# A change to a kernel

A Trainium2 kernel in Tile for eight cores. Each change is traced through the code before it is run; then its result is given, and at the end why.

## The inputs

From the reference program:

~~~python
kernel_name = 'mk_sandwich_d1_jaxref_r4_d6cbc8'
~~~

The reference program's inputs, by name, type and shape, before any split over the cores:

~~~text
L0_attn_x: bfloat16 [4, 1024, 256]
L0_attn_W_in: bfloat16 [512, 256]
L0_attn_conv_w: bfloat16 [256, 3]
L0_attn_W_x: bfloat16 [96, 256]
L0_attn_W_dt: bfloat16 [256, 64]
L0_attn_b_dt: bfloat16 [256]
L0_attn_A_log: bfloat16 [256, 16]
L0_attn_D_param: bfloat16 [256]
L0_attn_W_C: bfloat16 [256, 16]
L0_attn_W_out: bfloat16 [256, 256]
L0_ffn_gate_w: bfloat16 [8, 256]
L0_ffn_W1: bfloat16 [8, 256, 1024]
L0_ffn_b1: bfloat16 [8, 1024]
L0_ffn_W2: bfloat16 [8, 1024, 256]
L0_ffn_b2: bfloat16 [8, 256]
L0_ffn_sW1: bfloat16 [256, 1024]
L0_ffn_sb1: bfloat16 [1024]
L0_ffn_sW2: bfloat16 [1024, 256]
L0_ffn_sb2: bfloat16 [256]
~~~

## The kernel

This version passes the check below.

~~~python
from concourse import mybir
import concourse.bass as bass
from concourse.replica_groups import get_hbm_peer, logical_to_physical_core_id
from concourse.kernels.custom_comms.operand import get_peer_info
from concourse.libnrt import PhysicalAddress
F32 = mybir.dt.float32
BF = mybir.dt.bfloat16
ALU = mybir.AluOpType
AF = mybir.ActivationFunctionType
POOL = mybir.EngineType.Pool
ENG = mybir.EngineType
T, D, N, R, H, F, E = 1024, 256, 16, 64, 256, 1024, 8
L = 512
NCH = T // L
HL = L // 2
TB = HL // 128
KS = 3
C = 96
EPS = 1e-5
DTEPS = 1e-5
def input_shard_spec():
    return {
        "L0_attn_x": (("core_a", "core_b"), None, None),
        "L0_attn_W_dt": ("hbm", None),
        "L0_attn_b_dt": ("hbm",),
        "L0_attn_A_log": ("hbm", None),
        "L0_attn_D_param": ("hbm",),
        "L0_attn_W_C": ("hbm", None),
    }
def rank_pa(arm, r):
    base = arm.logical - arm.logical % 8
    phys = logical_to_physical_core_id(base + r, arm.node_id_4)
    return PhysicalAddress.from_phys(phys % 128, node_id=arm.node_id_4)
def kernel(tc, ins, outs):
    nc = tc.nc
    from contextlib import ExitStack
    with ExitStack() as ctx:
        _body(ctx, tc, nc, ins, outs)
def _body(ctx, tc, nc, ins, outs):
    I = lambda n: ins["L0_attn_" + n]
    G = lambda n: ins["L0_ffn_" + n]
    V, S, P_, PE = nc.vector, nc.scalar, nc.gpsimd, nc.tensor
    cst = ctx.enter_context(tc.sbuf_pool(name="cst", bufs=1))
    drm = ctx.enter_context(tc.tile_pool(name="drm", bufs=1, space=bass.MemoryType.DRAM))
    wk = ctx.enter_context(tc.sbuf_pool(name="wk", bufs=2))
    ps = ctx.enter_context(tc.psum_pool(name="ps", bufs=1))
    def psum(tag, shape, dt=F32):
        return ps.tile(shape, dt, name=tag, tag=tag, bufs={"w": 4, "bx": 2, "ss": 1, "acc": 1}[tag])
    spid = nc.sync.partition_id()
    sh = spid % 2
    x = I("x")[0]
    xt = wk.tile([128, 8, D], BF, name="xt", tag="p4", bufs=4)
    xv = x.rearrange("(j p) d -> p j d", p=128)
    nc.sync.dma_start(out=xt[:, 0:3], in_=xv[:, 0:3])
    nc.scalar.dma_start(out=xt[:, 3:5], in_=xv[:, 3:5])
    win = cst.tile([128, 4, D], BF, name="win")
    Win = I("W_in")
    cw = cst.tile([128, 2, 3], BF, name="cw")
    wxd = cst.tile([64, D], BF, name="wxd")
    wxb = cst.tile([16, D], BF, name="wxb")
    wxc = cst.tile([16, D], BF, name="wxc")
    wdt = cst.tile([128, R], BF, name="wdt")
    wc = cst.tile([128, N], BF, name="wc")
    vec = cst.tile([128, 2], BF, name="vec")
    alog = cst.tile([128, N], BF, name="alog")
    gw = cst.tile([8, H], BF, name="gw")
    nc.sync.dma_start(out=cw[:], in_=I("conv_w").rearrange("(k p) j -> p k j", p=128))
    nc.scalar.dma_start(out=win[:], in_=Win.rearrange("(k p) d -> p k d", p=128))
    wout = cst.tile([128, 2, D], BF, name="wout")
    nc.scalar.dma_start(out=wout[:], in_=I("W_out").rearrange("(k p) d -> p k d", p=128))
    nc.scalar.dma_start(out=alog[:], in_=I("A_log")[:, :])
    nc.sync.dma_start(out=wdt[:], in_=I("W_dt")[:, :])
    nc.sync.dma_start(out=wc[:], in_=I("W_C")[:, :])
    nc.sync.dma_start(out=wxd[:], in_=I("W_x")[0:64, :])
    nc.scalar.dma_start(out=wxb[:], in_=I("W_x")[64:80, :])
    nc.sync.dma_start(out=wxc[:], in_=I("W_x")[80:96, :])
    nc.sync.dma_start(out=xt[:, 5:8], in_=xv[:, 5:8])
    nc.sync.dma_start(out=gw[:], in_=G("gate_w")[:, :])
    with nc.allow_non_contiguous_dma(reason="per-partition vectors"):
        nc.sync.dma_start(out=vec[:, 0:1], in_=I("b_dt")[:].rearrange("(p o) -> p o", o=1))
        nc.sync.dma_start(out=vec[:, 1:2], in_=I("D_param")[:].rearrange("(p o) -> p o", o=1))
    xres = cst.tile([128, NCH, TB, D], BF, name="xres")
    for c in range(NCH):
        nc.sync.dma_start(
            out=xres[:, c],
            in_=x[bass.ds(sh * HL + c * L, HL), :].rearrange("(j p) d -> p j d", p=128))
    yr = cst.tile([128, NCH, HL], BF, name="yr")
    b1 = cst.tile([8, E, 128], BF, name="b1")
    nc.sync.dma_start(out=b1[:], in_=G("b1").rearrange("e (k f) -> k e f", k=8))
    sb1 = cst.tile([8, 128], BF, name="sb1")
    nc.sync.dma_start(out=sb1[:], in_=G("sb1").rearrange("(k f) -> k f", k=8))
    b2 = cst.tile([8, H], BF, name="b2")
    nc.sync.dma_start(out=b2[0:8], in_=G("b2")[:, :])
    sb2 = cst.tile([1, H], BF, name="sb2")
    nc.sync.dma_start(out=sb2[:], in_=G("sb2").rearrange("(o f) -> o f", o=1))
    sw1 = cst.tile([128, 2, F], BF, name="sw1")
    nc.sync.dma_start(out=sw1[:], in_=G("sW1").rearrange("(k p) f -> p k f", p=128))
    sw2 = cst.tile([128, 8, H], BF, name="sw2")
    nc.sync.dma_start(out=sw2[:], in_=G("sW2").rearrange("(k p) f -> p k f", p=128))
    wpd = drm.tile([NCH, 2 * E, HL], BF, name="wpd")
    big = drm.tile([NCH, 128, 8, TB, D], BF, name="big")
    w1 = cst.tile([128, E, 2, F], BF, name="w1")
    w2 = cst.tile([128, E, 8, H], BF, name="w2")
    def load_experts(es, after=None):
        for e in es:
            for dst, src in ((w1[:, e], G("W1")[e].rearrange("(k p) f -> p k f", p=128)),
                             (w2[:, e], G("W2")[e].rearrange("(k p) f -> p k f", p=128))):
                d = nc.sync.dma_start(out=dst, in_=src)
                if after is not None:
                    tc.add_manual_dep(d.ins, after.ins.name,
                                      mybir.DependencyInfo(mybir.DependencyClass.Sync, mybir.DependencyReason.DATA),
                                      reason="keeps the queues free for the exchange")
    load_experts(range(4))
    ident = cst.tile([128, 128], BF, name="ident")
    xnT = wk.tile([128, 2, T + 2], BF, name="xnT", tag="xnT", bufs=1)
    mhalf = cst.tile([128, 8], F32, name="mhalf")
    cmx = cst.tile([1, NCH], mybir.dt.int32, name="cmx")
    one1 = cst.tile([128, 1], F32, name="one1")
    zr = cst.tile([1, 128], BF, name="zr")
    tri = cst.tile([128, 128], BF, name="tri")
    ones = cst.tile([128, 128], BF, name="ones")
    io = cst.tile([128, C], F32, name="io")
    iop = cst.tile([128, 1], F32, name="iop")
    iob = cst.tile([128, C], BF, name="iob")
    sl = cst.tile([128, N], BF, name="sl")
    mv = cst.tile([128, 8, 2], F32, name="mv")
    rs = cst.tile([128, 8], F32, name="rs")
    cwf = cst.tile([128, 2, 3], F32, name="cwf")
    dg = cst.tile([128, 2, 3, 128], BF, name="dg")
    wcv = wk.tile([128, 2, 2, 3, 128], BF, name="wcv", tag="Pm", bufs=1)
    wdtT = cst.tile([64, 128], BF, name="wdtT")
    wcT = cst.tile([16, 128], BF, name="wcT")
    wbg = cst.tile([128, 48], BF, name="wbg")
    wbT = wbg[:, 0:32].rearrange("p (k n) -> p k n", k=2)
    gT = wbg[:, 32:48].rearrange("p (k n) -> p k n", k=2)
    wdc = cst.tile([128, 2, 2, 128], BF, name="wdc")
    vecf = cst.tile([128, 2], F32, name="vecf")
    xs = cst.tile([128, 2, T], BF, name="xs")
    sp = cst.tile([128, T], F32, name="sp")
    sz = cst.tile([128, NCH, TB, D], BF, name="sz")
    wzT = cst.tile([128, 2, D], BF, name="wzT")
    woT = cst.tile([128, 2, D], BF, name="woT")
    gsn = cst.tile([128, 8], F32, name="gsn")
    bT = cst.tile([128, 72], F32, name="bT")
    sb1T = bT[:, 64:72]
    def ln_stats(in_ap, mv_ap):
        st = wk.tile([128, 6], F32, name="st", tag="st", bufs=8)
        V.bn_stats(out=st[:], in_=in_ap)
        V.bn_aggr(out=mv_ap, in_=st[:])
    def rstd(out_ap, var_ap, eps=EPS):
        w = out_ap.shape[1]
        ve = wk.tile([128, 8], F32, name="ve", tag="ve", bufs=4)
        P_.tensor_scalar(out=ve[:, 0:w], in0=var_ap, scalar1=eps, scalar2=None, op0=ALU.add)
        P_.tensor_tensor(out=out_ap, in0=ve[:, 0:w], in1=mhalf[:, 0:w], op=ALU.pow)
    def attn_xn(lo_, hi_):
        for j in range(lo_, hi_):
            V.tensor_scalar(out=xt[:, j], in0=xt[:, j], scalar1=mv[:, j, 0:1], scalar2=rs[:, j:j + 1],
                            op0=ALU.subtract, op1=ALU.mult)
    def attn_tr(lo_, hi_, copy=None):
        j = lo_
        while j < hi_:
            w = min(2, hi_ - j)
            pt = psum("w", [128, 2, 256])
            for hb in range(2):
                for i in range(w):
                    PE.matmul(pt[:, hb, i * 128:(i + 1) * 128], xt[:, j + i, hb * 128:(hb + 1) * 128], ident[:],
                              start=True, stop=True)
            (copy or S.copy)(xnT[:, :, 1 + j * 128:1 + (j + w) * 128], pt[:, :, 0:w * 128])
            j += w
    na = cst.tile([128, N], F32, name="na")
    nab = cst.tile([128, N], F32, name="nab")
    def xs_mm(pt, t0, w, k, lo_=0, hi_=6):
        for i in range(lo_, hi_):
            hb, j = i // 3, i % 3
            PE.matmul(pt, wcv[:, hb, k, j], xnT[:, hb, t0 + j:t0 + j + w], start=i == 0, stop=i == 5)
    def tanh_(pt, w=512):
        e_ = wk.tile([128, 512], F32, name="sil", tag="f2k", bufs=4)
        S.activation(e_[:, 0:w], pt, AF.Tanh)
        return e_[:, 0:w]
    def silu_mult(out, pt, e_):
        V.scalar_tensor_tensor(out=out, in0=e_, scalar=1.0, in1=pt, op0=ALU.add, op1=ALU.mult)
    def dt_mm(t0, w):
        pt = psum("w", [128, 512])
        for k in range(2):
            PE.matmul(pt[:, 0:w], wdc[:, k, 0], xs[:, k, t0:t0 + w], start=k == 0, stop=k == 1)
        return pt
    def sp_in(pt, w):
        m = wk.tile([128, 512], F32, name="spm", tag="f2k", bufs=4)
        V.tensor_scalar(out=m[:, 0:w], in0=pt[:, 0:w], scalar1=vecf[:, 0:1], scalar2=40.0, op0=ALU.add, op1=ALU.min)
        return m
    def sp_exp(m, w):
        S.activation(m[:, 0:w], m[:, 0:w], AF.Exp)
    def sp_ln(m, w):
        S.activation(m[:, 0:w], m[:, 0:w], AF.Ln, bias=one1[:])
    def sp_out(pt, m, t0, w):
        V.scalar_tensor_tensor(out=sp[:, t0:t0 + w], in0=pt[:, 0:w], scalar=vecf[:, 0:1], in1=m[:, 0:w], op0=ALU.add, op1=ALU.max)
    def tr_weight(src, dst, sc):
        pt = psum("w", [128, 512])
        for hb in range(2):
            for k in range(2):
                PE.matmul(pt[:, hb * 256 + k * 128:hb * 256 + (k + 1) * 128], src(k, hb), ident[:], start=True, stop=True)
        S.activation(dst[:], pt[:].rearrange("p (h e) -> p h e", h=2), AF.Copy, scale=sc)
    def z_mm(c):
        pt = psum("acc" if c else "w", [128, 512])
        for tb in range(TB):
            for hb in range(2):
                PE.matmul(pt[:, tb * 256:(tb + 1) * 256],
                          xnT[:, hb, bass.ds(ph * HL + (1 + c * L + tb * 128), 128)],
                          wzT[:, hb], start=hb == 0, stop=hb == 1)
        return pt
    out_v = outs[0].rearrange("b (c h j p) d -> p b h c j d", c=NCH, h=2, p=128)
    out_w = outs[0].rearrange("b (c q p) d -> p b c q d", c=NCH, p=128)
    Ans = {}
    Us = {}
    G_ = [(0, n, 0, L // 2) for n in range(KS)] + [(0, n, L // 2, L) for n in range(KS)]
    G_ += [(0, n, 0, L) for n in range(KS, N)]
    S1 = len(G_)
    G_ += [(1, n, 0, L) for n in range(N)]
    def exps(lo_, hi_):
        for s in range(lo_, hi_):
            c, n, a, b = G_[s]
            if a == 0:
                Ans[c, n] = wk.tile([128, L], F32, name="An", tag="An", bufs=16)
            S.activation(Ans[c, n][:, a:b], sp[:, c * L + a:c * L + b], AF.Exp, bias=nab[:, n:n + 1], scale=na[:, n:n + 1])
    def prep_b(c, a=0, b=L):
        pt = psum("w", [128, 512])
        for q in range(a // 128, b // 128):
            for k in range(2):
                PE.matmul(pt[:, q * 16:(q + 1) * 16], xs[:, k, c * L + q * 128:c * L + (q + 1) * 128], wbT[:, k],
                          start=k == 0, stop=k == 1)
        return pt
    def prep_b2(c, pt, a=0, b=L):
        if a == 0:
            Us[c, "bt"] = wk.tile([128, L // 128, N], BF, name="bt", tag="bt", bufs=2)
        Us[c, "btq"] = b
        q0, q1 = a // 128, b // 128
        V.tensor_copy(Us[c, "bt"][:, q0:q1], pt[:, q0 * 16:q1 * 16].rearrange("p (q n) -> p q n", n=N))
    def prep_u(c, a=0, b=L, ev=None):
        if a == 0:
            Us[c, "u"] = wk.tile([128, L], BF, name="u", tag="u", bufs=1)
            Us[c, "uT"] = wk.tile([128, L // 128, 128], BF, name="uT", tag="uT", bufs=2)
        u, uT = Us[c, "u"], Us[c, "uT"]
        V.scalar_tensor_tensor(out=u[:, a:b], in0=sp[:, c * L + a:c * L + b], scalar=DTEPS,
                               in1=xs[:, bass.ds(vh, 1), c * L + a:c * L + b].rearrange("p o t -> p (o t)"),
                               op0=ALU.add, op1=ALU.mult)
        pt = psum("w", [128, 512])
        for q in range(a // 128, b // 128):
            PE.matmul(pt[:, q * 128:(q + 1) * 128], u[:, q * 128:(q + 1) * 128], ident[:], start=True, stop=True)
        (ev or S.copy)(uT[:, a // 128:b // 128], pt[:, a:b].rearrange("p (q d) -> p q d", d=128))
    def prep_c(c):
        pt = psum("w", [128, 512])
        for k in range(2):
            PE.matmul(pt[:], wdc[:, k, 1], xs[:, k, c * L:(c + 1) * L], start=k == 0, stop=k == 1)
        cb = wk.tile([128, L], BF, name="cb", tag="cb", bufs=2)
        S.copy(cb[:], pt[:])
        Us[c, "cb"] = cb
    def diag(s):
        if ("dg", s) in Us or s >= len(G_):
            return
        c, n, a, b = G_[s]
        q0, q1 = a // 128, b // 128
        dgb = Us["dg", s] = wk.tile([128, L // 128, 128], BF, name="dgb", tag="dgb", bufs=4)
        P_.affine_select(out=dgb[:, q0:q1], in_=Us[c, "bt"][:, q0:q1, n:n + 1].to_broadcast([128, q1 - q0, 128]),
                         compare_op=ALU.is_equal, fill=0.0, base=0,
                         pattern=[[0, q1 - q0], [-1, 128]], channel_multiplier=1)
    def heat(pt, k):
        for _ in range(k):
            PE.matmul(pt[:], ident[:], xnT[:, 0, 0:512], start=True, stop=True)
    def bx_mm(s, hot=None):
        diag(s)
        c, n, a, b = G_[s]
        bx = Us["bx", s] = psum("bx", [128, L])
        heat(bx, 1 if hot is None else hot)
        for q in range(a // 128, b // 128):
            PE.matmul(bx[:, q * 128:(q + 1) * 128], Us[c, "uT"][:, q], Us["dg", s][:, q], start=True, stop=True)
    def ss_zero(ss):
        PE.matmul(ss[:], zr[:], ones[0:1, 0:1].to_broadcast([1, L]), start=True, stop=False)
    def scan_pe(s, ss, hot=None):
        c, n, a, b = G_[s]
        def acc():
            PE.matmul(ss[:, a:b], ident[:], Us.pop(("sn", s))[:, a:b], start=c == 1 and n == 0, stop=n == N - 1)
        if n == N - 1:
            acc()
        if s + 2 < len(G_):
            bx_mm(s + 2, hot)
        if n < N - 1:
            acc()
    def scan_dve(s):
        c, n, a, b = G_[s]
        sn = Us["sn", s] = wk.tile([128, L], BF, name="sn", tag="sn", bufs=3)
        Us["last"] = V.tensor_tensor_scan(out=sn[:, a:b], data0=Ans[c, n][:, a:b], data1=Us["bx", s][:, a:b],
                             initial=0.0 if c == 0 and a == 0 else sl[:, n:n + 1], op0=ALU.mult, op1=ALU.add)
        if c + 1 < NCH and b < L:
            P_.tensor_copy(sl[:, n:n + 1], sn[:, b - 1:b])
        if s + 3 < len(G_) and Us.get((G_[s + 3][0], "btq"), 0) >= G_[s + 3][3]:
            diag(s + 3)
        if c + 1 < NCH and b == L:
            P_.tensor_copy(sl[:, n:n + 1], sn[:, b - 1:b])
    def scan_y(c, ss):
        cb = Us[c, "cb"]
        y = wk.tile([128, 2, HL], BF, name="y", tag="y", bufs=2)
        for i, hh in ((0, 1 - vh), (1, vh)):
            t1 = wk.tile([128, HL], F32, name="t1", tag="f2k", bufs=4)
            V.tensor_tensor(out=t1[:], in0=ss[:, bass.ds(hh * HL, HL)], in1=cb[:, bass.ds(hh * HL, HL)], op=ALU.mult)
            V.scalar_tensor_tensor(out=y[:, i], in0=xs[:, bass.ds(vh, 1), bass.ds(hh * HL + c * L, HL)].rearrange("p o t -> p (o t)"),
                                   scalar=vecf[:, 1:2], in1=t1[:], op0=ALU.mult, op1=ALU.add)
            yield y
    def route(c, y, st):
        x1 = wk.tile([128, TB, H], F32, name="x1", tag="x1", bufs=2)
        hi = wk.tile([128, TB, H], BF, name="hi", tag="hi", bufs=2)
        xh = wk.tile([128, TB, H], BF, name="xh", tag="xh", bufs=1)
        lo = wk.tile([128, TB, H], BF, name="lo", tag="lo", bufs=1)
        gt = wk.tile([128, TB, H], F32, name="gt", tag="f2k", bufs=4)
        mv1 = wk.tile([128, 2, TB, 2], F32, name="mv1", tag="mv1", bufs=2)
        rs1 = wk.tile([128, 2, TB], F32, name="rs1", tag="rs1", bufs=2)
        pt = psum("w", [128, 512])
        if c == 0:
            heat(pt, 4)
        for tb in range(TB):
            PE.matmul(pt[:, tb * 256:(tb + 1) * 256], y[:, 1, tb * 128:(tb + 1) * 128], woT[:, bass.ds(ph, 1)].rearrange("p o d -> p (o d)"), start=True, stop=False)
            PE.matmul(pt[:, tb * 256:(tb + 1) * 256], yr[:, c, tb * 128:(tb + 1) * 128], woT[:, bass.ds(1 - ph, 1)].rearrange("p o d -> p (o d)"), start=False, stop=True)
        yield "proj"
        V.tensor_tensor(out=gt[:], in0=pt[:].rearrange("p (j d) -> p j d", j=TB), in1=sz[:, c], op=ALU.mult)
        for tb in range(TB):
            ln_stats(gt[:, tb], mv1[:, 0, tb])
        rstd(rs1[:, 0], mv1[:, 0, :, 1])
        yield "ln1"
        for tb in range(TB):
            V.tensor_scalar(out=gt[:, tb], in0=gt[:, tb], scalar1=mv1[:, 0, tb, 0:1], scalar2=rs1[:, 0, tb:tb + 1],
                            op0=ALU.subtract, op1=ALU.mult)
        V.tensor_tensor(out=xh[:], in0=gt[:], in1=xres[:, c], op=ALU.add)
        V.tensor_tensor(out=x1[:], in0=gt[:], in1=xres[:, c], op=ALU.add)
        xT = wk.tile([128, 2, 2, HL], BF, name="xT", tag="xT", bufs=1)
        def transp(src, dst, hot=0):
            pt = psum("w", [128, 512])
            if c == 0:
                heat(pt, hot)
            for hb in range(2):
                for tb in range(TB):
                    o = hb * HL + tb * 128
                    PE.matmul(pt[:, o:o + 128], src[:, tb, hb * 128:(hb + 1) * 128], ident[:], start=True, stop=True)
            S.copy(dst, pt[:].rearrange("p (k t) -> p k t", k=2))
        transp(xh, xT[:, 0], 6)
        V.tensor_tensor(out=lo[:], in0=x1[:], in1=xh[:], op=ALU.subtract)
        yield "xh"
        transp(lo, xT[:, 1], 1)
        for tb in range(TB):
            ln_stats(x1[:, tb], mv1[:, 1, tb])
        rstd(rs1[:, 1], mv1[:, 1, :, 1])
        yield "lo"
        pl = psum("w", [128, 512])
        for tb in range(TB):
            i = 0
            for src in range(2):
                for hb in range(2):
                    PE.matmul(pl[:, tb * 8:(tb + 1) * 8], xT[:, src, hb, tb * 128:(tb + 1) * 128], gT[:, hb],
                              start=i == 0, stop=i == 3)
                    i += 1
        lg = wk.tile([128, TB, E], F32, name="lg", tag="lg", bufs=2)
        for tb in range(TB):
            V.scalar_tensor_tensor(out=lg[:, tb], in0=gsn[:], scalar=mv1[:, 1, tb, 0:1], in1=pl[:, tb * 8:(tb + 1) * 8],
                                   op0=ALU.mult, op1=ALU.add)
        m8 = wk.tile([128, TB, 8], F32, name="m8", tag="m8", bufs=2)
        i8 = wk.tile([128, TB, 8], mybir.dt.uint16, name="i8", tag="i8", bufs=2)
        for tb in range(TB):
            V.max(out=m8[:, tb], in_=lg[:, tb])
            V.max_index(out=i8[:, tb], in_max=m8[:, tb], in_values=lg[:, tb])
        mk = wk.tile([128, 2, TB, E], F32, name="mk", tag="mk", bufs=2)
        mb = wk.tile([128, TB, E], BF, name="mb", tag="mb", bufs=2)
        V.tensor_tensor(out=mk[:], in0=io[:, 0:8].unsqueeze(1).unsqueeze(1).to_broadcast([128, 2, TB, E]),
                        in1=i8[:, :, 0:2].rearrange("p j k -> p k j").unsqueeze(3).to_broadcast([128, 2, TB, E]), op=ALU.is_equal)
        V.tensor_tensor(out=mb[:], in0=mk[:, 0], in1=mk[:, 1], op=ALU.add)
        yield "mb"
        pp = psum("w", [128, 512])
        if c == 0:
            heat(pp, 1)
        for tb in range(TB):
            PE.matmul(pp[:, tb * 8:(tb + 1) * 8], tri[:], mb[:, tb], start=True, stop=tb == 0)
            for q in range(tb):
                PE.matmul(pp[:, tb * 8:(tb + 1) * 8], ones[:], mb[:, q], start=False, stop=q == tb - 1)
        for tb in range(TB):
            PE.matmul(pp[:, TB * 8:TB * 8 + 8], ones[:], mb[:, tb], start=tb == 0, stop=tb == TB - 1)
        for tb in range(TB):
            V.tensor_scalar(out=hi[:, tb], in0=x1[:, tb], scalar1=mv1[:, 1, tb, 0:1], scalar2=rs1[:, 1, tb:tb + 1],
                            op0=ALU.subtract, op1=ALU.mult)
        hT = wk.tile([128, 2, HL], BF, name="hT", tag="hT", bufs=2)
        transp(hi, hT[:], 0)
        st["hT"] = hT
        big_ = wk.tile([128, TB, E], F32, name="big_", tag="big_", bufs=2)
        V.tensor_scalar(out=big_[:], in0=mb[:], scalar1=-1024.0, scalar2=1024.0, op0=ALU.mult, op1=ALU.add)
        pos = wk.tile([128, TB, E], F32, name="pos", tag="pos", bufs=2)
        V.tensor_tensor(out=pos[:], in0=pp[:, 0:TB * 8].rearrange("p (j e) -> p j e", e=E), in1=big_[:], op=ALU.add)
        Pm = wk.tile([128, TB, E, C], BF, name="Pm", tag="Pm", bufs=1)
        wp = wk.tile([128, TB, 2, E], BF, name="wp", tag="wp", bufs=2)
        wtb, posb = wp[:, :, 0], wp[:, :, 1]
        V.tensor_copy(posb, pos[:])
        for hf in range(2):
            V.tensor_tensor(
                out=Pm[:, :, 4 * hf:4 * hf + 4], in0=iob[:].unsqueeze(1).unsqueeze(1).to_broadcast([128, TB, 4, C]),
                in1=posb[:, :, 4 * hf:4 * hf + 4].unsqueeze(3).to_broadcast([128, TB, 4, C]), op=ALU.is_equal)
        V.tensor_reduce(out=cmx[:, c:c + 1], in_=pp[0:1, TB * 8:TB * 8 + 8], op=ALU.max, axis=mybir.AxisListType.X)
        df = wk.tile([128, TB], F32, name="df", tag="df", bufs=2)
        V.tensor_tensor(out=df[:], in0=m8[:, :, 0], in1=m8[:, :, 1], op=ALU.subtract)
        V.tensor_tensor(out=df[:], in0=df[:], in1=rs1[:, 1], op=ALU.mult)
        th = wk.tile([128, TB], F32, name="th", tag="th", bufs=2)
        S.activation(th[:], df[:], AF.Tanh, scale=0.5)
        yield "th"
        wa = wk.tile([128, TB, 2], F32, name="wa", tag="wa", bufs=2)
        V.tensor_scalar(out=wa[:, :, 0], in0=th[:], scalar1=0.5, scalar2=0.5, op0=ALU.mult, op1=ALU.add)
        V.tensor_scalar(out=wa[:, :, 1], in0=th[:], scalar1=-0.5, scalar2=0.5, op0=ALU.mult, op1=ALU.add)
        for tb in range(TB):
            V.tensor_scalar(out=mk[:, 0, tb], in0=mk[:, 0, tb], scalar1=wa[:, tb, 0:1], scalar2=None, op0=ALU.mult)
            V.scalar_tensor_tensor(out=wtb[:, tb], in0=mk[:, 1, tb], scalar=wa[:, tb, 1:2], in1=mk[:, 0, tb],
                                   op0=ALU.mult, op1=ALU.add)
        yield "pm"
        xg = wk.tile([128, 2, E, C], BF, name="xg", tag="xg", bufs=2)
        for hf in range(2):
            for hb in range(2):
                pt = psum("w", [128, 512])
                if c == 0 and hf == 0 and hb == 0:
                    heat(pt, 4)
                for tb in range(TB):
                    PE.matmul(pt[:, 0:4 * C], hi[:, tb, hb * 128:(hb + 1) * 128], Pm[:, tb, 4 * hf:4 * hf + 4],
                              start=tb == 0, stop=tb == TB - 1)
                (V.tensor_copy if hb and c else S.copy)(xg[:, hb, 4 * hf:4 * hf + 4], pt[:, 0:4 * C].rearrange("p (e c) -> p e c", e=4))
        wT = wk.tile([2 * E, HL], BF, name="wT", tag="wT", bufs=2)
        pt = psum("w", [128, 512])
        for tb in range(TB):
            PE.matmul(pt[0:2 * E, tb * 128:(tb + 1) * 128], wp[:, tb].rearrange("p k e -> p (k e)"), ident[:], start=True, stop=True)
        S.copy(wT[:], pt[0:2 * E, 0:HL])
        nc.sync.dma_start(out=wpd[c], in_=wT[:])
        pwb = [wk.tile([C, 2, 4, HL], BF, name="pwb", tag="p4", bufs=4) for _ in range(2)]
        for hf in range(2):
            src = wpd[c].rearrange("(k e) t -> k e t", k=2)[:, 4 * hf:4 * hf + 4].rearrange("k e t -> k (e t)")
            nc.sync.dma_start(out=pwb[hf][:].rearrange("p k e t -> p k (e t)"),
                              in_=src.unsqueeze(0).to_broadcast([C, 2, 4 * HL]))
        st.update(x1=x1, xg=xg, Pm=Pm, hi=hi, posb=posb, wtb=wtb, wtT=wT, pwb=pwb)
        yield "xg"
    def shared_units(c, st):
        u = []
        st["sg"] = sg = {}
        def w1u(f2):
            if f2 == 0:
                sg["t"] = wk.tile([128, 8, HL], BF, name="sg", tag="p4", bufs=4)
            pt = psum("w", [128, 512])
            for f in range(2):
                fb = 2 * f2 + f
                for hb in range(2):
                    PE.matmul(pt[:, f * HL:(f + 1) * HL], sw1[:, hb, fb * 128:(fb + 1) * 128], st["hT"][:, hb],
                              start=hb == 0, stop=hb == 1)
            for f in range(2):
                fb = 2 * f2 + f
                S.activation(sg["t"][:, fb], pt[:, f * HL:(f + 1) * HL], AF.Gelu, bias=sb1T[:, fb:fb + 1])
        def w2u(tb, fh):
            if tb == 0 and fh == 0:
                st["accp"] = psum("ss" if c else "acc", [128, TB, H])
                PE.matmul(st["accp"][:], ones[0:1, :], sb2[:].unsqueeze(1).to_broadcast([1, TB, H]), start=True, stop=False)
            for fb in range(4 * fh, 4 * fh + 4):
                PE.matmul(st["accp"][:, tb], sg["t"][:, fb, tb * 128:(tb + 1) * 128], sw2[:, fb], start=False, stop=False)
        return ([(0.55, lambda f2=f2: w1u(f2)) for f2 in range(4)], [(0.55, lambda tb=tb, fh=fh: w2u(tb, fh)) for tb in range(TB) for fh in range(2)])
    def expert_units(c, st):
        hgs, yss = {}, {}
        def b2m():
            for tb in range(TB):
                PE.matmul(st["accp"][:, tb], st["wtT"][0:E, tb * 128:(tb + 1) * 128], b2[:], start=False, stop=False)
        def smu(e):
            if e == 0:
                st["Sm"] = wk.tile([C, E, HL], BF, name="Sm", tag="p4", bufs=4)
            V.scalar_tensor_tensor(out=st["Sm"][:, e], in0=st["pwb"][e // 4][:, 1, e % 4], scalar=iop[0:C, 0:1], in1=st["pwb"][e // 4][:, 0, e % 4],
                                   op0=ALU.is_equal, op1=ALU.mult)
        def A(e, f4):
            if f4 == 0:
                hgs[e] = wk.tile([128, 8, C], BF, name="hg", tag="hg", bufs=2)
            hg = hgs[e]
            pt = psum("w", [128, 512])
            pb = c == 0 and e < 2
            if pb:
                PE.matmul(pt[:, 0:4 * C], b1[:, e], ident[0:8, 4 * f4:4 * f4 + 4].unsqueeze(2).to_broadcast([8, 4, C]),
                          start=True, stop=False)
            for f in range(4):
                fb = 4 * f4 + f
                for hb in range(2):
                    PE.matmul(pt[:, f * C:(f + 1) * C], w1[:, e, hb, fb * 128:(fb + 1) * 128], st["xg"][:, hb, e],
                              start=hb == 0 and not pb, stop=hb == 1 and (f == 3 or not pb))
            if pb:
                S.activation(hg[:, 4 * f4:4 * f4 + 4], pt[:, 0:4 * C].rearrange("p (f c) -> p f c", f=4), AF.Gelu)
                return
            if c == 0:
                for f in range(4):
                    q = e * 8 + 4 * f4 + f
                    S.activation(hg[:, 4 * f4 + f], pt[:, f * C:(f + 1) * C], AF.Gelu, bias=bT[:, q:q + 1])
                return
            hp = wk.tile([128, 4, C], F32, name="hp", tag="f2k", bufs=4)
            V.tensor_tensor(out=hp[:], in0=pt[:, 0:4 * C].rearrange("p (f c) -> p f c", f=4), op=ALU.add,
                            in1=bT[:, e * 8 + 4 * f4:e * 8 + 4 * f4 + 4].unsqueeze(2).to_broadcast([128, 4, C]))
            S.activation(hg[:, 4 * f4:4 * f4 + 4], hp[:], AF.Gelu)
        pys = {}
        def B0(e):
            py = pys[e] = psum("w", [128, 512])
            for fb in range(4):
                PE.matmul(py[0:C, 0:H], hgs[e][:, fb], w2[:, e, fb], start=fb == 0, stop=False)
        def B(e):
            py = pys[e]
            for fb in range(4, 8):
                PE.matmul(py[0:C, 0:H], hgs[e][:, fb], w2[:, e, fb], start=False, stop=fb == 7)
            ys = yss[e] = wk.tile([C, H], BF, name="ys", tag="ys", bufs=2)
            S.copy(ys[:], py[0:C, 0:H])
        def Dm(e):
            for tb in range(TB):
                PE.matmul(st["accp"][:, tb], st["Sm"][:, e, tb * 128:(tb + 1) * 128], yss[e][:], start=False,
                          stop=e == E - 1 and tb == TB - 1)
        u = {}
        for e in range(E):
            u["A%d0" % e] = (0.45, lambda e=e: A(e, 0))
            u["A%d1" % e] = (0.45, lambda e=e: A(e, 1))
            u["b%d" % e] = (0.55, lambda e=e: B0(e))
            u["B%d" % e] = (0.55, lambda e=e: B(e))
            u["D%d" % e] = (0.3, lambda e=e: Dm(e))
            u["S%d" % e] = (0, lambda e=e: smu(e))
        u["b"] = (0.2, b2m)
        return u
    class Fill:
        def __init__(self):
            self.q = []
        def __call__(self, us):
            while self.q and us > 0.2:
                cost, fn = self.q.pop(0)
                fn()
                us -= cost
            return us
    def overflow(cnt, st):
        with tc.If(cnt > C, preferred_fallthrough_block=False):
            overflow_chunk(st)
    def overflow_chunk(st):
        with tc.For_i(0, E) as e:
            posr = wk.tile([128, TB], BF, name="posr", tag="posr", bufs=1)
            V.tensor_copy(posr[:].unsqueeze(2), st["posb"][:, :, bass.ds(e, 1)])
            with tc.For_i(1, -(-HL // C)) as r_:
                V.tensor_scalar(out=posr[:], in0=posr[:], scalar1=float(-C), scalar2=None, op0=ALU.add)
                Pr = wk.tile([128, TB, C], BF, name="Pr", tag="lo", bufs=1)
                V.tensor_tensor(out=Pr[:], in0=iob[:].unsqueeze(1).to_broadcast([128, TB, C]),
                                in1=posr[:].unsqueeze(2).to_broadcast([128, TB, C]), op=ALU.is_equal)
                pt = psum("w", [128, 512])
                for hb in range(2):
                    for tb in range(TB):
                        PE.matmul(pt[:, hb * C:(hb + 1) * C], st["hi"][:, tb, hb * 128:(hb + 1) * 128], Pr[:, tb],
                                  start=tb == 0, stop=tb == TB - 1)
                xr = wk.tile([128, 2, C], BF, name="xr", tag="xr", bufs=1)
                V.tensor_copy(xr[:], pt[:, 0:2 * C].rearrange("p (k c) -> p k c", k=2))
                pt = psum("w", [128, 512])
                for tb in range(TB):
                    PE.matmul(pt[0:C, tb * 128:(tb + 1) * 128], Pr[:, tb], ident[:], start=True, stop=True)
                for tb in range(TB):
                    PE.matmul(pt[0:C, HL:HL + 8], Pr[:, tb], st["wtb"][:, tb], start=tb == 0, stop=tb == TB - 1)
                Sr = wk.tile([C, HL], BF, name="Sr", tag="xh", bufs=1)
                wr = wk.tile([C, 8], F32, name="wr", tag="wr", bufs=1)
                V.tensor_copy(Sr[:], pt[0:C, 0:HL])
                V.tensor_copy(wr[:], pt[0:C, HL:HL + 8])
                wr1 = wk.tile([C, 1], F32, name="wr1", tag="wr1", bufs=1)
                V.tensor_copy(wr1[:], wr[:, bass.ds(e, 1)])
                hg = wk.tile([128, 8, C], BF, name="hgo", tag="hgo", bufs=1)
                for f4 in range(2):
                    pt = psum("w", [128, 512])
                    PE.matmul(pt[:, 0:4 * C], b1[:, bass.ds(e, 1)].rearrange("p o f -> p (o f)"),
                              ident[0:8, 4 * f4:4 * f4 + 4].unsqueeze(2).to_broadcast([8, 4, C]), start=True, stop=False)
                    for f in range(4):
                        fb = 4 * f4 + f
                        for hb in range(2):
                            PE.matmul(pt[:, f * C:(f + 1) * C],
                                      w1[:, bass.ds(e, 1), hb, fb * 128:(fb + 1) * 128].rearrange("p o f -> p (o f)"),
                                      xr[:, hb], start=False, stop=hb == 1 and f == 3)
                    S.activation(hg[:, 4 * f4:4 * f4 + 4], pt[:, 0:4 * C].rearrange("p (f c) -> p f c", f=4), AF.Gelu)
                py = psum("w", [128, 512])
                for fb in range(8):
                    PE.matmul(py[0:C, 0:H], hg[:, fb], w2[:, bass.ds(e, 1), fb].rearrange("p o f -> p (o f)"),
                              start=fb == 0, stop=fb == 7)
                ys = wk.tile([C, H], BF, name="yso", tag="u", bufs=1)
                S.activation(ys[:], py[0:C, 0:H], AF.Copy, scale=wr1[:])
                for tb in range(TB):
                    PE.matmul(st["accp"][:, tb], Sr[:, tb * 128:(tb + 1) * 128], ys[:], start=False, stop=False)
    def final(c, st):
        x1, acc = st["x1"], [st["accp"][:, tb] for tb in range(TB)]
        mv2 = wk.tile([128, TB, 2], F32, name="mv2", tag="mv2", bufs=2)
        rs2 = wk.tile([128, TB], F32, name="rs2", tag="rs2", bufs=2)
        ob = wk.tile([128, TB, H], BF, name="ob", tag="ob", bufs=2)
        of = wk.tile([128, TB, H], F32, name="of", tag="f2k", bufs=4)
        st["ob"] = ob
        for tb in range(TB):
            ln_stats(acc[tb], mv2[:, tb])
        rstd(rs2[:], mv2[:, :, 1])
        yield
        for tb in range(TB):
            V.tensor_scalar(out=of[:, tb], in0=acc[tb], scalar1=mv2[:, tb, 0:1], scalar2=rs2[:, tb:tb + 1],
                            op0=ALU.subtract, op1=ALU.mult)
            V.tensor_tensor(out=ob[:, tb], in0=of[:, tb], in1=x1[:, tb], op=ALU.add)
    def exchange(cc, send_y, send_o):
        for arm in tc.SwitchCoreId([POOL], n=128):
            r = arm.logical % 8
            h = r & 1
            if send_y is not None:
                c, y = send_y
                p = get_hbm_peer(arm.pa)
                cc.remote_dma(yr[:, c], y[:, 0], remote_sem=cc.sems[c], pid=p.peer_pid,
                              routing_id=p.peer_routing_id, dma_engine_mask=p.peer_dma_mask)
            if send_o is not None:
                c, ob = send_o
                sem = cc.sems[NCH + c]
                if r != 0:
                    p = get_peer_info(arm.pa, rank_pa(arm, 0))
                    cc.remote_dma(big[c, :, r], ob[:], remote_sem=sem, pid=p.peer_pid,
                                  routing_id=p.peer_routing_id, dma_engine_mask=p.peer_dma_mask)
                else:
                    tot = sum(bin(get_peer_info(rank_pa(arm, q), arm.pa).peer_dma_mask).count("1") for q in range(1, 8))
                    cc.wait_inc(sem, tot, acquire=[big[c, :, 1:]])
        if send_y is not None:
            cc.wait_inc(cc.sems[send_y[0]], 16, acquire=[yr[:, send_y[0]]])
    def final_last(c, st):
        x1, acc = st["x1"], [st["accp"][:, tb] for tb in range(TB)]
        mv2 = wk.tile([128, TB, 2], F32, name="mv2", tag="mv2", bufs=2)
        rs2 = wk.tile([128, TB], F32, name="rs2", tag="rs2", bufs=2)
        nb = wk.tile([128, 1], F32, name="nb", tag="nb", bufs=1)
        ob = st["ob"] = wk.tile([128, TB, H], BF, name="ob", tag="ob", bufs=2)
        of = wk.tile([128, TB, H], F32, name="of", tag="f2k", bufs=4)
        ln_stats(acc[0], mv2[:, 0])
        rstd(rs2[:, 0:1], mv2[:, 0:1, 1])
        ln_stats(acc[1], mv2[:, 1])
        rstd(rs2[:, 1:2], mv2[:, 1:2, 1])
        V.tensor_scalar(out=of[:, 0], in0=acc[0], scalar1=mv2[:, 0, 0:1], scalar2=rs2[:, 0:1], op0=ALU.subtract, op1=ALU.mult)
        V.tensor_tensor(out=ob[:, 0], in0=of[:, 0], in1=x1[:, 0], op=ALU.add)
        V.scalar_tensor_tensor(out=nb[:], in0=mv2[:, 1, 0:1], scalar=-1.0, in1=rs2[:, 1:2], op0=ALU.mult, op1=ALU.mult)
        S.activation(of[:, 1], acc[1], AF.Identity, bias=nb[:], scale=rs2[:, 1:2])
        yield
        V.tensor_tensor(out=ob[:, 1], in0=of[:, 1], in1=x1[:, 1], op=ALU.add)
    def send_block(cc, c, ob, tb):
        for arm in tc.SwitchCoreId([POOL], n=128):
            r = arm.logical % 8
            sem = cc.sems[NCH + c + tb]
            if r != 0:
                p = get_peer_info(arm.pa, rank_pa(arm, 0))
                cc.remote_dma(big[c, :, r, tb], ob[:, tb], remote_sem=sem, pid=p.peer_pid,
                              routing_id=p.peer_routing_id, dma_engine_mask=p.peer_dma_mask)
            else:
                tot = sum(bin(get_peer_info(rank_pa(arm, q), arm.pa).peer_dma_mask).count("1") for q in range(1, 8))
                cc.wait_inc(sem, tot, acquire=[big[c, :, 1:, tb]])
    def store_own(c, ob, tb):
        o = outs[0].rearrange("b (c h j p) d -> c j p b h d", c=NCH, h=2, p=128)[c, tb]
        with tc.If(spid == 0):
            nc.sync.dma_start(out=o[:, 0, 0], in_=ob[:, tb])
    def store_block(c, tb):
        o = outs[0].rearrange("b (c h j p) d -> c j p b h d", c=NCH, h=2, p=128)[c, tb]
        v = big[c, :, :, tb].rearrange("p (b h) d -> p b h d", h=2)
        with tc.If(spid == 0):
            nc.sync.dma_start(out=o[:, :, 1], in_=v[:, :, 1])
            nc.sync.dma_start(out=o[:, 1:4, 0], in_=v[:, 1:4, 0])
    def store(c, ob):
        o = outs[0].rearrange("b (c q p) d -> c p b q d", c=NCH, p=128)[c]
        with tc.If(spid == 0):
            nc.sync.dma_start(out=o[:, 0, 0:TB], in_=ob[:])
            nc.sync.dma_start(out=o[:, 0, TB:], in_=big[c, :, 1])
            for b in range(1, 4):
                nc.sync.dma_start(out=o[:, b], in_=big[c, :, 2 * b:2 * b + 2].rearrange("p h j d -> p (h j) d"))
    with tc.manual_schedule(engines={ENG.PE, ENG.Activation, ENG.DVE, ENG.Pool}):
        warm = wk.tile([128, 512], BF, name="warm", tag="y", bufs=2)
        V.memset(warm[:], 0.5)
        vh = nc.vector.partition_id() % 2
        ph = nc.tensor.partition_id() % 2
        wps = psum("acc", [128, 512])
        def warmup(k):
            for i in range(k):
                PE.matmul(wps[:], warm[:, 0:128], warm[:], start=True, stop=True)
        warmup(8)
        P_.memset(ident[:], 1.0)
        P_.affine_select(out=ident[:], in_=ident[:], compare_op=ALU.is_equal, fill=0.0, base=0,
                         pattern=[[-1, 128]], channel_multiplier=1)
        P_.memset(xnT[:, :, 0:1], 0.0)
        P_.memset(xnT[:, :, T + 1:T + 2], 0.0)
        P_.memset(mhalf[:], -0.5)
        P_.memset(one1[:], 1.0)
        P_.memset(zr[:], 0.0)
        P_.memset(ones[:], 1.0)
        P_.memset(tri[:], 1.0)
        P_.affine_select(out=tri[:], in_=tri[:], compare_op=ALU.is_gt, fill=0.0, base=0,
                         pattern=[[1, 128]], channel_multiplier=-1)
        P_.iota(io[:], [[1, C]], base=0, channel_multiplier=0, allow_small_or_imprecise_dtypes=True)
        P_.tensor_copy(iob[:], io[:])
        P_.iota(iop[:], [[0, 1]], base=0, channel_multiplier=1, allow_small_or_imprecise_dtypes=True)
        S.preload_act_table_set("exp_and_others")
        S.activation(na[:], alog[:], AF.Exp)
        for j in range(3):
            ln_stats(xt[:, j], mv[:, j])
        rstd(rs[:, 0:3], mv[:, 0:3, 1])
        for j in range(3, 5):
            ln_stats(xt[:, j], mv[:, j])
        rstd(rs[:, 3:5], mv[:, 3:5, 1])
        V.tensor_copy(cwf[:], cw[:])
        def wconv(k):
            for j in range(3):
                V.tensor_scalar(out=dg[:, k, j], in0=ident[:], scalar1=cwf[:, k, j:j + 1], scalar2=0.5, op0=ALU.mult, op1=ALU.mult)
        def wconv_mm(k):
            for hb in range(2):
                pt = psum("w", [128, 512])
                PE.matmul(pt[:, 0:384], win[:, k, hb * 128:(hb + 1) * 128], dg[:, k], start=True, stop=True)
                S.copy(wcv[:, hb, k], pt[:, 0:384].rearrange("p (j e) -> p j e", j=3))
        wconv(0)
        attn_xn(0, 3)
        wconv(1)
        attn_xn(3, 5)
        ptw = psum("ss", [128, 512])
        PE.matmul(ptw[0:64, 0:128], wdt[:], ident[:], start=True, stop=True)
        PE.matmul(ptw[0:16, 128:256], wc[:], ident[:], start=True, stop=True)
        S.copy(wdtT[:], ptw[0:64, 0:128])
        S.copy(wcT[:], ptw[0:16, 128:256])
        pz = psum("bx", [128, 512])
        for hb in range(2):
            for k in range(2):
                PE.matmul(pz[:, hb * 256 + k * 128:hb * 256 + (k + 1) * 128], win[:, 2 + k, hb * 128:(hb + 1) * 128], ident[:],
                          start=True, stop=True)
        wconv_mm(0)
        attn_tr(0, 2)
        attn_tr(2, 3)
        ptw = psum("ss", [128, 512])
        for k in range(2):
            PE.matmul(ptw[:, k * 256:k * 256 + 128], wxd[:, k * 128:(k + 1) * 128], wdtT[:], start=True, stop=True)
            PE.matmul(ptw[:, k * 256 + 128:k * 256 + 256], wxc[:, k * 128:(k + 1) * 128], wcT[:], start=True, stop=True)
        wconv_mm(1)
        ln_stats(xt[:, 5], mv[:, 5])
        attn_tr(3, 5, V.tensor_copy)
        S.copy(wdc[:], ptw[:].rearrange("p (k j d) -> p k j d", k=2, j=2))
        V.tensor_copy(vecf[:], vec[:])
        V.tensor_scalar(out=na[:], in0=na[:], scalar1=-1.0, scalar2=None, op0=ALU.mult)
        V.tensor_scalar(out=nab[:], in0=na[:], scalar1=DTEPS, scalar2=None, op0=ALU.mult)
        W2 = L // 2
        pa, ta = [], []
        def conv0(k, a):
            pa.append(psum("w", [128, 512]))
            xs_mm(pa[-1][:, 0:W2], a, W2, k)
            ta.append(tanh_(pa[-1][:, 0:W2], W2))
        def silu0(i):
            silu_mult(xs[:, i % 2, (i // 2) * W2:(i // 2 + 1) * W2], pa[i][:, 0:W2], ta[i])
        conv0(0, 0)
        silu0(0)
        conv0(1, 0)
        S.activation(wzT[:], pz[:].rearrange("p (h e) -> p h e", h=2), AF.Copy, scale=0.5)
        ln_stats(xt[:, 6], mv[:, 6])
        silu0(1)
        ptw = psum("acc", [128, 512])
        PE.matmul(ptw[:, 256:272], wxb[:, 0:128], ident[0:16, 0:16], start=True, stop=True)
        PE.matmul(ptw[:, 272:288], wxb[:, 128:256], ident[0:16, 0:16], start=True, stop=True)
        PE.matmul(ptw[:, 288:296], gw[:, 0:128], ident[0:8, 0:8], start=True, stop=True)
        PE.matmul(ptw[:, 296:304], gw[:, 128:256], ident[0:8, 0:8], start=True, stop=True)
        S.copy(wbg[:], ptw[:, 256:304])
        conv0(0, W2)
        ln_stats(xt[:, 7], mv[:, 7])
        rstd(rs[:, 5:8], mv[:, 5:8, 1])
        silu0(2)
        conv0(1, W2)
        S.preload_act_table_set("natural_log_exp_and_others")
        pda = dt_mm(0, W2)
        pb = prep_b(0, 0, W2)
        ma = sp_in(pda, W2)
        silu0(3)
        prep_b2(0, pb, 0, W2)
        sp_exp(ma, W2)
        sp_ln(ma, W2)
        for s in range(KS):
            diag(s)
        pdb = dt_mm(W2, W2)
        pb = prep_b(0, W2, L)
        mb_ = sp_in(pdb, W2)
        prep_b2(0, pb, W2, L)
        sp_exp(mb_, W2)
        exps_q = [0]
        def ex(k):
            exps(exps_q[0], exps_q[0] + k)
            exps_q[0] += k
        ss = psum("ss", [128, L])
        def hot(k):
            for _ in range(k):
                PE.matmul(ss[:], warm[:, 0:128], warm[:], start=True, stop=True)
        hot(7)
        attn_xn(5, 8)
        sp_out(pda, ma, 0, W2)
        prep_u(0, 0, W2, V.tensor_copy)
        ex(1)
        sp_ln(mb_, W2)
        ex(2)
        sp_out(pdb, mb_, W2, W2)
        hot(2)
        bx_mm(0, 0)
        bx_mm(1, 0)
        ss_zero(ss)
        scan_dve(0)
        scan_pe(0, ss, 0)
        prep_u(0, W2, L)
        ex(2)
        scan_dve(1)
        scan_pe(1, ss, 0)
        scan_dve(2)
        scan_pe(2, ss, 0)
        ex(2)
        xs1 = [psum("w", [128, 512]) for _ in range(2)]
        cc = None
        for s in range(KS, S1):
            n = s - KS
            scan_dve(s)
            scan_pe(s, ss, 0 if n < 8 else 1)
            if n == 0:
                attn_tr(5, 8)
                ex(KS + 10 - exps_q[0])
            p = s - KS - 1
            if 0 <= p < 6:
                xs_mm(xs1[p // 3][:], L, L, p // 3, 2 * (p % 3), 2 * (p % 3) + 2)
            if n == 5:
                ptz0 = z_mm(0)
            if n == 6:
                S.preload_act_table_set("exp_and_others")
                e0 = tanh_(xs1[0][:])
                e1 = tanh_(xs1[1][:])
                ez0 = tanh_(ptz0[:])
                ex(KS + 14 - exps_q[0])
            if n == 9:
                silu_mult(xs[:, 0, L:2 * L], xs1[0][:], e0)
                silu_mult(xs[:, 1, L:2 * L], xs1[1][:], e1)
                ptd = dt_mm(L, L)
                S.preload_act_table_set("softplus")
                S.activation(sp[:, L:2 * L], ptd[:], AF.Softplus, bias=vecf[:, 0:1])
                S.preload_act_table_set("exp_and_others")
                ptb = prep_b(1)
                ex(S1 - exps_q[0])
            if n == 10:
                pt = psum("w", [128, 512])
                PE.matmul(pt[:, 64:72], sb1[:], ident[0:8, 0:8], start=True, stop=True)
                for e in range(E):
                    PE.matmul(pt[:, e * 8:(e + 1) * 8], b1[:, e], ident[0:8, 0:8], start=True, stop=True)
                for hb in range(2):
                    PE.matmul(pt[:, 72:80], ones[:], gT[:, hb], start=hb == 0, stop=hb == 1)
                S.copy(bT[:], pt[:, 0:72])
                S.activation(gsn[:], pt[:, 72:80], AF.Copy, scale=-1.0)
            if n == 11:
                silu_mult(sz[:, 0], ptz0[:].rearrange("p (j d) -> p j d", j=TB), ez0.rearrange("p (j d) -> p j d", j=TB))
                prep_b2(1, ptb)
                cc = ctx.enter_context(
                    tc.collective(replica_groups=[list(range(8))], shared_outs=[yr[:], big[:]], sems=2 * NCH + 1))
            if n == 12:
                prep_c(0)
            if n == 13:
                prep_u(1)
                tr_weight(lambda k, hb: wout[:, k, hb * 128:(hb + 1) * 128], woT, 1.0)
                ex(6)
        yg = scan_y(0, ss)
        y0 = next(yg)
        diag(S1 + 3)
        exchange(cc, (0, y0), None)
        next(yg)
        f0, f1 = {}, {}
        ss1 = psum("ss", [128, L])
        fill = Fill()
        pend = []
        nx = [0]
        def flush(hot=None):
            while pend:
                scan_pe(S1 + pend.pop(0), ss1, hot)
        def scans(k):
            for _ in range(k):
                if nx[0] < N:
                    scan_dve(S1 + nx[0])
                    pend.append(nx[0])
                    nx[0] += 1
        scans(1)
        load_experts(range(4, E), after=Us["last"])
        ex(6)
        nsc = {"proj": 0, "ln1": 1, "xh": 0, "lo": 1, "mb": 0, "th": 0, "pm": 0, "xg": 0}
        u0, u1 = expert_units(0, f0), expert_units(1, f1)
        sa0, sb0 = shared_units(0, f0)
        sa1, sb1_ = shared_units(1, f1)
        def pick(u, o):
            return [u[k] for k in o.split()]
        for lab in route(0, y0, f0):
            if lab == "xg":
                for _, fn in pick(u0, "A00 A01"):
                    fn()
            flush()
            if lab in ("ln1", "lo"):
                scans(1)
            if lab == "th":
                silu_mult(sz[:, 1], ptz1[:].rearrange("p (j d) -> p j d", j=TB), ez1.rearrange("p (j d) -> p j d", j=TB))
            if lab == "pm":
                scans(1)
            if lab == "xg":
                scans(1)
            if lab == "proj":
                ptz1 = z_mm(1)
            if lab == "xh":
                ex(2)
            if lab == "lo":
                ex(len(G_) - exps_q[0])
            if lab == "mb":
                S.preload_act_table_set("gelu_and_others")
                ez1 = tanh_(ptz1[:])
        rest = "S0 b0 B0 A20 A21 S1 S2 S3 b1 B1 D0"
        for e in range(3, E):
            rest += " A%d0 A%d1 b%d B%d D%d" % (e, e, e - 1, e - 1, e - 2)
        q0 = pick(u0, "A10 A11") + sa0 + pick(u0, "b0 B0 A20 A21 b1 B1") + sb0[0:1] + pick(u0, "A30")
        q0 += sb0[1:2] + pick(u0, "A31 S0 b2") + sb0[2:3] + pick(u0, "D0 B2 S1 A40") + sb0[3:4] + pick(u0, "A41 D1 S2 b3 B3 b D2 S3")
        for e in range(5, E):
            q0 += pick(u0, "A%d0 A%d1 b%d B%d D%d S%d" % (e, e, e - 1, e - 1, e - 2, e - 1))
        q0 += pick(u0, "S7")
        fill.q = q0 + pick(u0, "b7 B7") + sa1[0:1] + pick(u0, "D6") + sa1[1:2] + pick(u1, "A00 A01") + [(0, lambda: overflow(cnt0, f0))] + pick(u0, "D7") + sb1_[0:1]
        fill(0.9)
        flush(0)
        cr = 0
        while nx[0] < N:
            scans(1)
            cr = min(0.3, fill(0.62 + cr) or 0)
            flush(0)
            if nx[0] == 9:
                prep_c(1)
        cnt0 = nc.values_load(cmx[0:1, 0:1], min_val=0, max_val=HL)
        yg = scan_y(1, ss1)
        y1 = next(yg)
        exchange(cc, (1, y1), None)
        next(yg)
        fill(1.6)
        fl = {"proj": 0, "ln1": 4.8, "xh": 1.0, "lo": 2.4, "mb": 2.9, "th": 1.0, "pm": 0.8, "xg": 0}
        for lab in route(1, y1, f1):
            fill(fl[lab])
        fill(100)
        rest = ""
        for e in range(3, E):
            rest += " A%d0 A%d1 S%d b%d B%d D%d" % (e, e, e - 1, e - 1, e - 1, e - 2)
        fill.q = sa1[2:3] + pick(u1, "A10 A11") + sa1[3:4] + pick(u1, "b0 B0 A20 A21") + sb1_[1:2] + pick(u1, "b1 B1 S0 S1 b D0")
        cnts = []
        fill.q += [(0, lambda: cnts.append(nc.values_load(cmx[0:1, 1:2], min_val=0, max_val=HL)))]
        fill.q += sb1_[2:3] + pick(u1, rest + " S7 b7 B7 D6") + sb1_[3:4] + [(0, lambda: overflow(cnts[0], f1))] + pick(u1, "D7")
        fill(2.2)
        fin = final(0, f0)
        next(fin)
        fill(1.6)
        next(fin, None)
        exchange(cc, None, (0, f0["ob"]))
        fill(100)
        fin = final_last(1, f1)
        next(fin)
        send_block(cc, 1, f1["ob"], 0)
        for _ in fin:
            pass
    store(0, f0["ob"])
    with tc.manual_schedule(engines={ENG.SP, ENG.Pool}):
        store_own(1, f1["ob"], 0)
        store_own(1, f1["ob"], 1)
        send_block(cc, 1, f1["ob"], 1)
        store_block(1, 0)
        store_block(1, 1)
~~~

## The check

Each version is built for the chip and then run in the instruction-level simulator with its race detector on. The run must end, and the outputs must be finite and agree with the reference within bounds. A version can fail by a data race, a semaphore race, a deadlock, NaN or inf, wrong values, a read of memory that it has not written, or a refusal by the build. The simulator fills memory that was never written with NaN and refuses most reads of bytes that still belong to an earlier tile. Tile gives a tile its slot at its first write; tiles of one tag take their slots in the order in which the code first writes them, while other ready work may be reordered; a deadlock over slots is found when the kernel is built. The race detector takes semaphore waits and drains, with what follows from them, as order. Queue order serves between TensorE's matmuls and transposes, except in the row-tile case below; on another engine it does not order a compute instruction's write after an earlier compute instruction's read, whatever the distance. It also counts as data races, when nothing orders them, two engines on one PSUM bank and 32-partition quadrant, reads included; two matmuls from different row tiles of one tiling mode into one bank and quadrant; and two Pool instructions in which different Q7 cores both read or both write the same 16 partitions, the cores being counted from each operand's start partition. A wait on an engine's compute instruction covers its earlier compute instructions. Most reads of SBUF or PSUM bytes last written under another tensor's name are refused, padding included.

## Change 1, to the kernel above

~~~diff
--- before.py
+++ after.py
@@ -905,7 +905,7 @@
         for e in range(5, E):
             q0 += pick(u0, "A%d0 A%d1 b%d B%d D%d S%d" % (e, e, e - 1, e - 1, e - 2, e - 1))
         q0 += pick(u0, "S7")
-        fill.q = q0 + pick(u0, "b7 B7") + sa1[0:1] + pick(u0, "D6") + sa1[1:2] + pick(u1, "A00 A01") + [(0, lambda: overflow(cnt0, f0))] + pick(u0, "D7") + sb1_[0:1]
+        fill.q = q0 + pick(u0, "b7 B7") + sa1[0:1] + pick(u0, "D6") + sa1[1:2] + pick(u1, "A00 A01") + sb1_[0:1]
         fill(0.9)
         flush(0)
         cr = 0
@@ -928,11 +928,15 @@
         rest = ""
         for e in range(3, E):
             rest += " A%d0 A%d1 S%d b%d B%d D%d" % (e, e, e - 1, e - 1, e - 1, e - 2)
-        fill.q = sa1[2:3] + pick(u1, "A10 A11") + sa1[3:4] + pick(u1, "b0 B0 A20 A21") + sb1_[1:2] + pick(u1, "b1 B1 S0 S1 b D0")
-        cnts = []
-        fill.q += [(0, lambda: cnts.append(nc.values_load(cmx[0:1, 1:2], min_val=0, max_val=HL)))]
-        fill.q += sb1_[2:3] + pick(u1, rest + " S7 b7 B7 D6") + sb1_[3:4] + [(0, lambda: overflow(cnts[0], f1))] + pick(u1, "D7")
-        fill(2.2)
+        cnt1 = nc.values_load(cmx[0:1, 1:2], min_val=0, max_val=HL)
+        def both():
+            overflow(cnt0, f0)
+            overflow(cnt1, f1)
+        fill.q = sa1[2:3] + pick(u1, "A10 A11") + sa1[3:4] + pick(u1, "b0 S0 S1 B0") + [(0, both)] + pick(u0, "D7")
+        fill(100)
+        fill.q = pick(u1, "A20 A21") + sb1_[1:2] + pick(u1, "b1 B1 b D0") + sb1_[2:3] + pick(u1, rest + " S7 b7 B7 D6") + sb1_[3:4]
+        fill.q += pick(u1, "D7")
+        fill(0.6)
         fin = final(0, f0)
         next(fin)
         fill(1.6)
~~~

### Trace

1. The diff, in order.
   - Hunk 1: the first long `fill.q` loses `overflow(cnt0, f0)` and `pick(u0, "D7")`. `sb1_[0:1]` now follows `A00 A01` of chunk 1. It touches chunk 0's `accp` (PSUM tag `acc`), chunk 1's `accp` (tag `ss`), and `Sm`, `ys`.
   - Hunk 2a: `cnts` and its lambda go. `cnt1 = nc.values_load(cmx[0:1, 1:2], ...)` is called directly after `fill(100)`.
   - Hunk 2b: `both()` calls the two overflows. The new queue is `sa1[2:3]`, A10 A11, `sa1[3:4]`, "b0 S0 S1 B0" of `u1`, `both`, then D7 of `u0`, drained by `fill(100)`. Tags touched: `hg`, `w`, `f2k`, `p4`, `ys`, `acc` and `ss` (the two `accp`), and the overflow's `lo`, `xh`, `u`, `posr`, `xr`, `wr`, `wr1`, `hgo`.
   - Hunk 2c: the rest of chunk 1 goes into a further queue; `fill(2.2)` becomes `fill(0.6)`.

2. Accumulation order on chunk 0's `accp`. The group opens at `sb0[0]` with `start=True`. D0 to D6 add, then the overflow with `stop=False`, then D7 with `stop=e == E - 1 and tb == TB - 1`. D6 stays in the first queue, and D7 still follows overflow 0. `final(0, f0)` reads after the `fill(100)` that drains D7. The sum keeps the same terms.

3. Is chunk 1's `accp` open when overflow 1 adds to it? `w2u(0, 0)` creates it with `psum("ss" if c else "acc", ...)` and a `start=True` matmul. That is `sb1_[0]`, at the tail of the first queue, drained by the `fill(100)` after `route(1, ...)`. It reads `sg["t"]` blocks 0 to 3, and `sa1[0:1]`, `sa1[1:2]` write blocks 0 to 3 earlier. Both halves hold.

4. `cnt1`: `cmx[:, 1:2]` is written by the `tensor_reduce` in route 1 before label "th", so the count exists when it is loaded. `posb`, `hi` and `wtb` of chunk 0 come from tags `wp` and `hi` with `bufs=2`. Only two chunks allocate them, so chunk 0's data survive to the late overflow.

5. `ys`, `bufs=2`. Writers in order are u0 B6, u0 B7, u1 B0. u1 B0 needs the slot of `ys` 6, whose last reader is u0 D6 in the first queue. `ys` 7 stays live for D7, and u1 B1 comes after D7. Two live tiles fit two slots. `hg`, also two: u0's tiles 6 and 7 finish at u0 B6 and B7, so u1's 0 and 1 take their places.

6. Overflow scratch. `Pr` has tag `lo`, `Sr` has `xh`, `yso` has `u`, each with one buffer. The last routing readers of `lo` and `xh` are in route 1, and `u`'s last reader is the transpose in `prep_u(1)`. All of them precede `both`. The second overflow reuses the same slots after the first, in program order.

7. Tag `p4` has `bufs=4`. Its tiles are `xt`, two `pwb` per chunk, one `sg` per chunk and one `Sm` per chunk. First writes by hand:
   - `xt` takes one slot; its last reader is `attn_tr(5, 8)`.
   - Route 0 at "xg" writes `pwb0[0]` and `pwb0[1]`, two more slots.
   - `sa0[0]` writes `sg0`, the fourth.
   - u0 S0 writes `Sm0`, in the slot that `xt` gave up.
   - `sa1[0]` writes `sg1`, and route 1 at "xg" writes `pwb1[0]` and `pwb1[1]`. These three take the slots of `pwb0[0]`, `pwb0[1]` and `sg0`, whose readers (u0 S0 to S7 and `sb0`) stand earlier.
   
   After that the four holders are `Sm0`, `sg1`, `pwb1[0]` and `pwb1[1]`.

8. The next first write of the tag is u1 S0: `if e == 0: st["Sm"] = wk.tile([C, E, HL], BF, name="Sm", tag="p4", bufs=4)`, followed by the `V.scalar_tensor_tensor` that writes it. Which holder can be released before it?
   - `sg1` is still read by `sb1_[1]` to `sb1_[3]`, which stand in the queue after this one.
   - `pwb1[0]` is read by this very S0 and by S1 to S3; `pwb1[1]` by S4 to S7, later still.
   - `Sm0` is read by `Dm(7)`: `PE.matmul(st["accp"][:, tb], st["Sm"][:, e, ...], yss[e][:], ...)`. That is u0 D7, now placed after `both`.
   
   So the only slot that can come free is `Sm0`'s, and it comes free after D7.

9. Can D7 run while S0 is held on VectorE? The code stands under `tc.manual_schedule(engines={ENG.PE, ENG.Activation, ENG.DVE, ENG.Pool})`, so the order on TensorE and VectorE is the written one. On VectorE: S0, S1, then the overflow blocks. On TensorE: the overflow blocks, then D7. The overflow sits in `tc.If(cnt > C, ...)`, scheduled as a discrete unit, and its body holds VectorE work (`V.tensor_copy(posr[:]...)`, the `Pr` compare) that feeds TensorE matmuls.

   The chain is: S0 needs the slot of `Sm0`; its release needs D7; D7 on TensorE stands behind the `If`; the `If`'s VectorE part stands behind S0. The cycle is closed.

10. Does it depend on the count? At run time an untaken branch might let TensorE pass, but slots are settled when the kernel is built, and the body is part of that order whatever `cnt0` holds. The `If` cannot be placed before S0 on VectorE, nor D7 before the `If` on TensorE. No data value removes the cycle.

11. Did the earlier order have it? There, u0 D7 was in the first queue, drained before u1 S0 was ever issued, so `Sm0` was free by then. Moving D7 behind S0 and S1 of chunk 1 creates the dependence.

12. Remaining places. In the last queue, `rest` begins at A30 with S2, after S0 and S1; B1 and D0 follow their inputs, and `b` adds while `accp` is open. `fill(0.6)` changes only how much is issued before `final(0, f0)`. No further fault shows here.

13. Weighing: the `p4` cycle is certain on every schedule allowed by the written engine order, and it arises before anything executes. Accumulation, counts, `ys` and scratch tags closed. The forecast is a deadlock over slots: `Sm` of chunk 1 waits for a slot that only D7 of chunk 0 frees, behind an overflow block queued after that same wait. The build should find it.

Verdict before the run: it deadlocks (chance of passing: 4 in 100).

### Result

The version deadlocked.

~~~text
concourse.bass_interp.DeadlockException: Deadlock detected!
Tile Sm_2018 (needed by I-2019, InstTensorScalarPtr from kernel.py::469) is waiting for a slot of tag 'p4' of pool 'wk' (bufs=4); all of that tag's slots are held by Sm_1572, pwb_1916, pwb_1917, sg_1885.
If the tiles on a line above must be live at the same time, raise bufs= for their tag or give some of them another tag.
Core 0, ins I-2020, InstTensorScalarPtr from kernel.py::469 deadlocked waiting for instruction I-2019, InstTensorScalarPtr from kernel.py::469 to start in instruction I-2020
Core 0, ins I-2027, BassTileConditionalBlock from kernel.py::532 deadlocked waiting for instruction I-2020, InstTensorScalarPtr from kernel.py::469 to start in instruction I-2027
Core 0, ins I-2111, BassTileConditionalBlock from kernel.py::532 deadlocked waiting for instruction I-2099, InstMatmult from kernel.py::575 to start in instruction I-2111
Core 0, ins I-2111, BassTileConditionalBlock from kernel.py::532 deadlocked waiting for instruction I-2033, BassTileBranchHintPlaceholder from kernel.py::535 to start in instruction I-2111
Core 0, ins I-2111, BassTileConditionalBlock from kernel.py::532 deadlocked waiting for instruction I-2074, InstTensorCopy from kernel.py::560 to start in instruction I-2111
Core 0, ins I-2111, BassTileConditionalBlock from kernel.py::532 deadlocked waiting for instruction I-2030, BassTileBranchHintPlaceholder from kernel.py::535 to start in instruction I-2111
Core 0, ins I-2111, BassTileConditionalBlock from kernel.py::532 deadlocked waiting for instruction I-2071, InstTensorCopy from kernel.py::557 to start in instruction I-2111
Core 0, ins I-2111, BassTileConditionalBlock from kernel.py::532 deadlocked waiting for instruction I-2027, BassTileConditionalBlock from kernel.py::532 to start in instruction I-2111
Core 0, ins I-2111, BassTileConditionalBlock from kernel.py::532 deadlocked waiting for instruction I-2046, BassTileBranchHintPlaceholder from kernel.py::538 to start
~~~

## Trying a fix

Steps 7 to 9 found it: `Sm_2018` is chunk 1's `Sm`, wanted by S0 (I-2019); S1 (I-2020) and the first overflow (I-2027) queue behind. `Sm_1572` is chunk 0's, freed only by D7. The repair puts S0 and S1 after D7, keeping both overflows together.

~~~diff
--- before.py
+++ after.py
@@ -933,5 +933,5 @@
             overflow(cnt0, f0)
             overflow(cnt1, f1)
-        fill.q = sa1[2:3] + pick(u1, "A10 A11") + sa1[3:4] + pick(u1, "b0 S0 S1 B0") + [(0, both)] + pick(u0, "D7")
+        fill.q = sa1[2:3] + pick(u1, "A10 A11") + sa1[3:4] + pick(u1, "b0 B0") + [(0, both)] + pick(u0, "D7") + pick(u1, "S0 S1")
         fill(100)
         fill.q = pick(u1, "A20 A21") + sb1_[1:2] + pick(u1, "b1 B1 b D0") + sb1_[2:3] + pick(u1, rest + " S7 b7 B7 D6") + sb1_[3:4]
~~~

D7 of chunk 0 now precedes the first write of chunk 1's `Sm`, so one `p4` slot is free while `sg` and both `pwb` stay live. S0 and S1 still precede D0 and D1. `ys` holds 7 and chunk 1's 0 until D7, two tiles in two slots. Both `accp` groups are open at the overflows. The remaining risk is a second fault in the paired conditional blocks, such as two counts live at once; it weighs little. Chance of passing: 90 in 100.

The patched version passed the check.

The run confirms that with chunk 0's D7 before chunk 1's S0 the build finds a slot for every tile, and that the outputs agree; the patched version was not run on a chip. The patch cures the fault. It gives up S0 and S1 of chunk 1 ahead of the overflow blocks on VectorE. The two could also stand in the next queue, anywhere before D0.

## Why change 1 failed

A tile takes its slot at its first write, as the stated check says, and with `bufs=4` the fifth tile of `p4` needs the last reader of one of the four holders to be ordered ahead of that write. Under `tc.manual_schedule` the written order on VectorE and TensorE decides this, conditional blocks included. Before the change D7 of chunk 0 sat in the first long queue, drained before any S0 of chunk 1.

On a chip. The build stops while the instructions are being ordered, so no program exists and nothing reaches a chip.

The trace in hindsight. The forecast was right for the right cause. Step 8 decided it by finding the one holder that could be released, and step 9 closed the cycle through the overflow blocks; the count of holders in step 7 holds too.

The failing run settles that the cycle exists at the build, and does not test steps 2 to 6 on accumulation, `ys`, `hg` and the scratch tags. The patched version keeps the accumulation order, both overflows together and the same use of those tags, and its pass bears them out in that order. It does not show which overflow branches the inputs took. Step 10's remark that an untaken branch "might let TensorE pass" at run time was not tested and not needed.

To carry over. When a reorder delays the last reader of one chunk's tile past another chunk's first write in the same tag, list the holders of that tag's slots at that write and check that the last reader of at least one of them does not itself stand behind that write, directly or through the written order of the manually scheduled engines, conditional blocks included.
